# A change to a kernel

A Trainium2 kernel in raw Bass. Each change is traced through the code before it is run; then its result is given, and at the end why.

## The inputs

From the reference program:

~~~python
kernel_name = 'mk_flamingo_gated_d1_seqx_r4_2a2c68'
~~~

The reference program's inputs, by name, type and shape:

~~~text
x: float32 [4, 1024, 256]
ctx_1024: float32 [4, 77, 256]
g_xattn: float32 [1]
g_ffn: float32 [1]
L0_xattn_W_q: float32 [256, 256]
L0_xattn_b_q: float32 [256]
L0_xattn_W_k: float32 [256, 256]
L0_xattn_b_k: float32 [256]
L0_xattn_W_v: float32 [256, 256]
L0_xattn_b_v: float32 [256]
L0_xattn_W_o: float32 [256, 256]
L0_xattn_b_o: float32 [256]
L0_ffn_ln_g: float32 [256]
L0_ffn_ln_b: float32 [256]
L0_ffn_Wr: float32 [256, 7]
L0_ffn_W1: float32 [7, 256, 1024]
L0_ffn_W3: float32 [7, 256, 1024]
L0_ffn_W2: float32 [7, 1024, 256]
L0_ffn_W1s: float32 [256, 1024]
L0_ffn_W3s: float32 [256, 1024]
L0_ffn_W2s: float32 [1024, 256]
~~~

## The kernel

This version passes the check below. Parts that the changes do not touch are left out, as marked.

~~~python
from contextlib import ExitStack
import concourse.bass as bass
import concourse.mybir as mybir
F32 = mybir.dt.float32
F32R = mybir.dt.float32r
I32 = mybir.dt.int32
U32 = mybir.dt.uint32
ALU = mybir.AluOpType
ACT = mybir.ActivationFunctionType
AX = mybir.AxisListType
P = 128
B, S, D = 4, 1024, 256
SK = 77
H, DH = 16, 16
FF = 1024
# ... lines 16 to 18 left out
T = B * S
N = 512
TT = N // P
NB = T // N
KD = D // P
NF = FF // P
NPAIR = H // 2
NG = 2
# ... lines 27 to 29 left out
HALF = CAP // 2
NTT = T // P
NSL = E * NR
WCOLS = KD * FF
PIECE = 512
NPIECE = 3 * WCOLS // PIECE
RING = 4
NSMALL = 10 + KD * E
NQST = 13
XE_BANK = (3, 4, 5, 4)
XT_AT = (6, 8, 10, 12)
TP = 2 * TT
NPAIRS = 3
NPICK = 12
# ... lines 44 to 50 stand in the diff
    def __init__(self, i, c):
        self.i, self.c = i, c
        self.n = i * 2 + c
    def at(self, n):
        return isinstance(self.n, int) and self.n == n
    def next(self):
        return Turn(self.i, 1) if self.c == 0 else Turn(self.i + 1, 0)
    def prev(self):
        return Turn(self.i, 0) if self.c == 1 else Turn(self.i - 1, 1)
def norm(do, b):
    do("stats_x", b)
    do("scale_x", b)
    do("residual", b)
def first_period(do, b):
# ... lines 65 to 98 left out
    do("route_const")
# ... lines 100 to 111 left out
    do("shared_lo", 10, NPIECE)
# ... lines 113 to 119 left out
def second_period(do, b):
# ... lines 121 to 123 left out
    def up(k):
        do("up", f, k)
    def down(k):
        do("down", f, k)
    up(0)
    do("maxima_T", b)
    do("stack_maxima", b)
    up(1)
    do("hidden", f, 1)
# ... lines 133 to 141 left out
    up(2)
    do("attention_hi", b)
    nxt("transpose_x")
    up(3)
# ... lines 146 to 151 left out
    down(0)
    down(1)
    nxt("maxima", 0)
    up(4)
    do("transpose_z", b)
    down(2)
    up(5)
    do("logits", b)
    down(3)
    do("logits_T", b)
    do("pick", b, 0)
    up(6)
    nxt("maxima", 1)
    down(4)
    nxt("maxima", 2)
    down(5)
    nxt("maxima", 3)
    do("pick", b, 1)
    up(7)
    nxt("maxima_T")
    nxt("stack_maxima")
    down(6)
    do("last_hidden", f)
# ... lines 175 to 177 left out
    down(7)
    do("shared_out", f)
def period(do, b):
# ... lines 181 to 184 left out
    def up(k):
        do("up", f, k)
    def down(k):
        do("down", f, k)
# ... lines 189 to 192 left out
    if not odd:
        do("gate_exps", f)
    do("scores", b, 1)
    up(0)
# ... lines 197 to 199 left out
    else:
        do("count", f)
    do("attention_hi", b)
    up(1)
    if not odd:
        do("counted", f)
    nxt("transpose_x")
    up(2)
# ... lines 208 to 212 left out
    do("norm2", b)
    down(0)
    down(1)
    nxt("maxima", 0)
    up(3)
    do("transpose_z", b)
    up(4)
    if not odd:
        do("positions", f)
    down(2)
    do("logits", b)
    up(5)
    do("logits_T", b)
    if odd:
# ... lines 227 to 232 stand in the diff
    nxt("maxima", 2)
    down(4)
    nxt("maxima", 3)
    if b.at(NB - 2):
        do("pick", b, 0)
    if odd or b.at(NB - 2):
        do("pick", b, 1)
    down(5)
    nxt("maxima_T")
    nxt("stack_maxima")
    up(7)
    if not odd:
        do("place", f, 0)
    down(6)
    do("last_hidden", f)
    nxt("first_scores")
# ... lines 249 to 254 stand in the diff
        do("stats_x", n.next())
    down(7)
    do("shared_out", f)
def last_period(do, b):
    f = b.prev()
    def up(n, e=f):
        do("up", e, n)
    def down(n, e=f):
        do("down", e, n)
    do("scores", b, 0)
    do("gate_exps", f)
    do("scores", b, 1)
    up(0)
    do("place", f.prev(), 1)
# ... lines 269 to 317 stand in the diff
            do("first_tokens", 0)
        if k >= 2:
            down(k - 2, b)
    do("last_hidden", b)
    down(NF - 2, b)
    do("first_tokens", 1)
    down(NF - 1, b)
    do("shared_out", b)
class Group:
    def __init__(self, b):
        single = b.at(NB - 2) or b.at(NB - 1)
        self.n = b.n - NB + 2 + NPAIRS if single else b.i
        self.pair = not single
        self.t0 = TT if b.at(NB - 1) else 0
        self.nt = TT if single else TP
        self.tiles = slice(self.t0, self.t0 + self.nt)
        self.placed = b.n if single else b.n - 1
    def choices(self, c):
        return slice(c, c + 1) if self.pair else slice(0, 2)
def token_blocks(eng, steps):
    def do(step, *args):
        if step in steps:
            steps[step](*args)
    start, end = Turn(0, 0), Turn(NB // 2 - 1, 1)
    first_period(do, start)
    second_period(do, start.next())
    with eng.Fori(1, NB // 2 - 1) as i:
        period(do, Turn(i, 0))
# ... lines 346 to 351 stand in the diff
        expert(Turn(i, 1))
    expert(Turn(E // 2 - 1, 0))
    expert(Turn(E // 2 - 1, 1))
    expert(Turn(E // 2, 0))
def has_second_next(e):
    return not (e.at(E - 2) or e.at(E - 1))
def column_tile(p, w):
    return SLOT * (p % 2 * 2 + w)
def place_in_tile(p):
    return p % 4 // 2
def feature_at(h):
    p, w = h // 2, h % 2
# ... lines 364 to 369 stand in the diff
    return 6 if b.at(0) else 4
def logits_T_bank(b):
    return 7 if b.at(0) else 3
def count_bank(b):
    return 4 if b.at(NB - 2) or b.at(NB - 1) else 3
def place_bank(b, c):
    return 3 if c == 1 else 5
def max_banks(b, t):
    if b.at(0):
        return (0, 1, 2) if t % 2 else (3, 4, 5)
    if b.at(1):
        return (3, 4, 5) if t % 2 else (0, 1, 2)
    return 3, 4, 5
def maxT_bank(b):
# ... lines 384 to 398 left out
def build(nc, a, out):
# ... lines 400 to 416 left out
    W1_ = ar(48, 2, 3, WCOLS)
# ... lines 418 to 447 left out
    sil = [af(40, N), af(42, N)]
    xn = af(44, TT, D)
    gf = sb("hidden", [P, 2, N])
    stage = [af(0, WCOLS), af(8, WCOLS)]
# ... lines 452 to 485 left out
    bank = [ctx.enter_context(nc.psum_tensor(f"bank{j}", [P, 512], F32)) for j in range(8)]
# ... lines 487 to 490 left out
    r_oh = sb("one_hots", [P, 2, TP, E])
# ... lines 492 to 506 left out
    def one_hot_rows(b, c):
        g = Group(b)
        return ar(96 if b.at(NB - 1) else 64, TP, RT).rearrange("p (c t) r -> p c t r", t=g.nt)
    def one_hot_values(b, c):
        g = Group(b)
        return ar(100 if b.at(NB - 1) else 68, TP, 3, NSL).rearrange("p (c t) k s -> p c t k s", t=g.nt)
    names = """passed consts_loaded small_loaded ctx_loaded wk_loaded wq_loaded stage_loaded0 stage_loaded1 shared_loaded0 shared_loaded1 shared_loaded2 x_loaded0 x_loaded1 ident_ready zeros_ready ones_ready pool_const
    tanh_done wkq_lo wsplit_hi wsplit_lo tbo_ready ctx_hi ctx_lo wr_hi wr_ready kps_ready k_hi k_lo k_stored vps_ready v_ready
    mv_ready rstd_pre rstd_ready xn_ready xb_ready xT_ready xh_ready xl_ready q_ready qh_ready ql_ready
    qst_loaded qst_rest_loaded kst_loaded kbd_loaded vst_ready m_ready m_done mT_ready mtr_ready
    scores_ready exp_done pv_done pv_read norm_step attn_done ah_ready al_ready oproj_ready x1_ready mv2_ready rstd2_pre rstd2_ready
    z_ready z_stored zT_ready hh_ready hf_ready hl_ready lg_ready lgs_ready lgT_ready lg_low lg_done
    a_ready b_ready sil_done gmul_done gh_ready gl_ready acc_ready acc_done out_stored0 out_stored1
    dve_s1 dve_s2 choose_step slot_step table_step r_onehots r_counts counts_read r_totals rexp_done gates_ready r_const
    oh_row oh_column gate_parts oh_val placed place_added tok_next
    gather_idx gathered0 gathered1 scattered ye_free
    xeT_ready xe_hi xe_f xe_lo sidx_ready gw_ready""".split()
    sig = {n: sem(n) for n in names}
# ... lines 525 to 540 left out
    def matrix(e, m):
        buf = (e.c + m) % 2
        order = [(0, 0), (0, 2), (1, 1)] if buf == 0 else [(0, 1), (1, 0), (1, 2)]
        before = 16 if buf == 0 else 0
        return buf, (e.i * 3 + order.index((e.c, m)) + 1) * 16 + before
# ... lines 546 to 551 left out
    def _(sp):
# ... lines 553 to 564 left out
        def load_shared(h):
            if h >= 3:
                sp.wait_ge(sig["wsplit_lo"], NSTEP0 + 2 * (h - 2))
            if h == 5:
                sp.wait_ge(sig["xT_ready"], 2 * KD)
            m, part = h // 2, h % 2
            kk = wsv[m].shape[1] // 2
            sp.dma_start(sh_stage[h].rearrange("p (k f) -> p k f", k=kk), wsv[m][:, part * kk:(part + 1) * kk])\
# ... lines 573 to 587 left out
        def load_keys(b):
            if b.c == 0:
# ... lines 590 to 599 left out
                for base, part in ((0, 0), (32, 0), (64, 1)):
                    for w in range(2):
                        sp.dma_start(kst[base + 16 * w:base + 16 * w + 16, :, w, :].bitcast(F32), ks[part, w, :, :, bt, :])\
# ... lines 603 to 618 left out
        def store_z(b):
            sp.wait_ge(sig["z_ready"], (b.n + 1) * TT)
            sp.dma_start(z_rows[b.n], zb).then_inc(sig["z_stored"], 16)
            if not (b.at(NB - 2) or b.at(NB - 1)):
                sp.dma_start(xb[b.c], x_rows[b.n + 2]).then_inc(x_loaded[b.c], 16)
        def store_out(b):
            if b.at(NB - 1):
# ... lines 626 to 628 left out
        def load_weights(e):
            for j in range(3):
                sp.wait_ge(sig["wsplit_lo"], (e.n * 3 + 3 + j) * NSTEP0)
                buf, _ = matrix(e, j)
                sp.dma_start(stage[buf].rearrange("p (k f) -> p k f", k=wv[j].shape[2]), wv[j][e.n])\
# ... lines 634 to 637 left out
        def first_weights(b):
            store_z(b)
            if b.at(NB - 1):
                load_weights(Turn(0, 0))
        token_blocks(sp, {"bias_keys": first_keys, "keys": load_keys, "stack": stack_queries,
                          "stack_maxima": stack_maxima, "norm2": first_weights, "more_shared": more_shared,
                          "shared_out": store_out})
        with_experts(sp, expert)
        for c in range(2):
            sp.wait_ge(out_stored[c], 16 * NB // 2 + 16 * c)
        sp.wait_ge(sig["scattered"], 16 * NR * E)
    @block.gpsimd
    def _(pool):
        st = Steps(pool, sig["pool_const"], 0)
        def do(ins):
            st.did(ins)
            st.wait()
        pool.sem_inc(sig["ye_free"], 1)
        pool.sem_inc(sig["wsplit_lo"], 2)
# ... lines 657 to 661 left out
        pool.sem_inc(sig["placed"], 1)
# ... lines 663 to 669 left out
        do(pool.affine_select(out=kneg, in_=kneg.bitcast(F32), compare_op=ALU.not_equal, fill=-1.0, base=0,
                              pattern=[[-1, H], [0, SK]], channel_multiplier=1))
# ... lines 672 to 674 left out
        do(pool.affine_select(out=lower[:, :], in_=mones[:, :], compare_op=ALU.is_gt, fill=0.0, base=0,
                              pattern=[[1, P]], channel_multiplier=-1))
# ... lines 677 to 690 left out
        def weights(first):
            if first < 2:
                return
            for j in range(2, 4):
                pool.wait_ge(sig["wsplit_hi"], j + 1)
                pool.tensor_tensor(wat[:, 1, j], watt_stage[:, j], wat[:, 0, j].bitcast(F32), ALU.subtract)\
                    .then_inc(sig["wsplit_lo"], 1)
            pool.wait_ge(sig["wr_hi"], 1)
            pool.tensor_tensor(wrs[:, :, E:2 * E], wrf, wrs[:, :, 0:E].bitcast(F32), ALU.subtract).then_inc(sig["wr_ready"], 1)
        def split_shared(first, last):
            for n in range(first, last):
                m, col, h = n // NSTEP0, n % NSTEP0 * PIECE, n // 2
                pool.wait_ge(sig["wsplit_hi"], NSTEP0 + n + 1)
                pool.tensor_tensor(W0[:, 1, m, col:col + PIECE], sh_stage[h][:, n % 2 * PIECE:(n % 2 + 1) * PIECE],
                                   W0[:, 0, m, col:col + PIECE].bitcast(F32), ALU.subtract).then_inc(sig["wsplit_lo"], 1)
        def shared_weights():
            split_shared(0, 6)
        def attention_lo(b, half):
            if half == 0:
                return
            for k in range(KD):
                pool.wait_ge(sig["ah_ready"], b.n * KD + k + 1)
                aT = q_of(b)
                pool.tensor_tensor(aT[:, 1, k], att[:, k], aT[:, 0, k].bitcast(F32), ALU.subtract)\
# ... lines 715 to 730 left out
            pool.wait_ge(sig["rstd2_pre"], b.n + 1)
            pool.tensor_tensor(rstd[1][:, :], vs[1][:, :], nhalf[:, :], ALU.pow).then_inc(sig["rstd2_ready"], 1)
        def route_const():
            pool.memset(r_cum[:, :, :, :], 0.0).then_inc(sig["r_const"], 1)
            pool.iota(r_col[:, :], pattern=[[1, NSL]], base=-8 * NR, channel_multiplier=0,
                      allow_small_or_imprecise_dtypes=True).then_inc(sig["r_const"], 1)
            pool.memset(r_tab[:, :, :, :], 0.0).then_inc(sig["r_const"], 1)
            pool.iota(r_em8[:, :], pattern=[[1, E]], base=-8, channel_multiplier=0,
                      allow_small_or_imprecise_dtypes=True).then_inc(sig["r_const"], 1)
            pool.iota(r_tok[:, :, :], pattern=[[0, 2], [P, TP]], base=1, channel_multiplier=1,
                      allow_small_or_imprecise_dtypes=True).then_inc(sig["r_const"], 1)
            pool.iota(r_iota[:, :], pattern=[[1, P]], base=0, channel_multiplier=0,
                      allow_small_or_imprecise_dtypes=True).then_inc(sig["r_const"], 1)
            pool.iota(r_steps[:, :], pattern=[[RT, NR - 1]], base=RT, channel_multiplier=0,
# ... lines 745 to 757 stand in the diff
            nc = 1 if g.pair else 2
            wide = lambda v: v[:, cs, g.tiles].unsqueeze(3).broadcast_to([P, nc, g.nt, NSL])
            v = one_hot_values(b, c)
            pool.wait_ge(sig["oh_column"], n + 1)
            if b.at(1) and c == 0:
                pool.wait_ge(sig["r_const"], 8)
            if g.pair and c == 0:
                pool.wait_ge(sig["tok_next"], g.n + 1)
            pool.tensor_tensor(v[:, :, :, 0], v[:, :, :, 2].bitcast(F32), wide(r_tok), ALU.mult)\
                .then_inc(sig["oh_val"], 1)
            if c == 0:
                pool.wait_ge(sig["gates_ready"], g.n + 2)
                apart(pool)
                pool.tensor_scalar(r_gh[:, :, g.tiles], r_g[:, :, g.tiles], 1.0, None, ALU.mult).then_inc(sig["gate_parts"], 1)
                pool.wait_ge(sig["gate_parts"], g.n * 2 + 3)
                pool.tensor_tensor(r_gl[:, :, g.tiles], r_g[:, :, g.tiles], r_gh[:, :, g.tiles].bitcast(F32), ALU.subtract)\
# ... lines 774 to 778 left out
            pool.tensor_tensor(v[:, :, :, 2], v[:, :, :, 2].bitcast(F32), wide(r_gl), ALU.mult)\
                .then_inc(sig["oh_val"], 1)
            if g.pair and c == 1:
                pool.tensor_scalar(r_tok[:, :, :], r_tok[:, :, :], float(2 * N), None, ALU.add).then_inc(sig["tok_next"], 1)
        def gather(e):
            pool.wait_ge(sig["gather_idx"], e.n + 1)
            apart(pool)
            for t in range(NR):
                pool.indirect_dma_start(xg[e.c][0:RT, t, :], None, zscr,
                                        bass.IndirectOffsetOnAxis(ap=gidx[e.c][0:RT, t:t + 1].bitcast(U32), axis=0))\
                    .then_inc(gathered[e.c], 16)
        def first_gather():
            pool.wait_ge(sig["z_stored"], 16 * NB)
            gather(Turn(0, 0))
# ... lines 793 to 799 stand in the diff
        def expert(e):
            for half in range(2):
                if half == 1 and has_second_next(e):
                    pool.wait_ge(sig["xeT_ready"], (e.n + 1) * 2 * KD)
                    gather(e.next().next())
                pool.wait_ge(sig["acc_done"], T // P + (e.n * 2 + half + 1) * (NR // 2))
                apart(pool)
                for t in range(half * NR // 2, (half + 1) * NR // 2):
                    pool.indirect_dma_start(out2, bass.IndirectOffsetOnAxis(ap=sidx[e.c][0:RT, t:t + 1].bitcast(U32), axis=0),
                                            ye[0:RT, t, :], None, bounds_check=T - 1, oob_is_err=False,
                                            compute_op=ALU.add).then_inc(sig["scattered"], 16)
            pool.wait_ge(sig["scattered"], (e.n + 1) * NR * 16)
            pool.sem_inc(sig["ye_free"], 1)
        with_experts(pool, expert)
    @block.scalar
    def _(act):
        def split_attention(j):
            act.copy(wat[:, 0, j], watt_stage[:, j]).then_inc(sig["wsplit_hi"], 1)
# ... lines 818 to 838 left out
        def split_shared(h):
            act.wait_ge(shared_loaded[h % 3], 16 * (h // 3 + 1))
            for j in range(2):
                m, col = h // 2, (h % 2 * 2 + j) * PIECE
                act.copy(W0[:, 0, m, col:col + PIECE], sh_stage[h][:, j * PIECE:(j + 1) * PIECE])\
                   .then_inc(sig["wsplit_hi"], 1)
# ... lines 845 to 867 left out
        def exps(b, p):
            if b.at(0) and p == 0:
                act.wait_ge(sig["wsplit_lo"], NSTEP0)
# ... lines 871 to 879 left out
        def scores(b, half):
# ... lines 881 to 883 left out
                return
            act.wait_ge(sig["attn_done"], b.n * NG + 1)
            act.copy(q_of(b)[:, 0, 0], att[:, 0]).then_inc(sig["ah_ready"], 1)
        def attention_hi(b):
            act.wait_ge(sig["attn_done"], (b.n + 1) * NG)
            act.copy(q_of(b)[:, 0, 1], att[:, 1]).then_inc(sig["ah_ready"], 1)
        def transpose_z(b):
            for k in range(KD):
                act.wait_ge(sig["zT_ready"], b.n * KD + k + 1)
                act.activation(hTs[b.c][:, 0, k], bank[z_bank(b) + k][:, :], ACT.Identity, bias=lnb[:, k:k + 1],
                               scale=lng[:, k:k + 1]).then_inc(sig["hh_ready"], 1)
        def logits(b):
            act.wait_ge(sig["lg_ready"], b.n + 1)
            act.copy(lgs, bank[logits_bank(b)][0:2 * E, :]).then_inc(sig["lgs_ready"], 1)
# ... lines 898 to 912 stand in the diff
            if j == 0:
# ... lines 914 to 930 stand in the diff
            act.wait_ge(sig["gates_ready"], g.n + 1)
            act.activation(r_e2[:, g.tiles], r_d[:, g.tiles], ACT.Exp).then_inc(sig["rexp_done"], 1)
        def store_last(b):
            if b.at(NB - 1):
                act.wait_ge(sig["acc_done"], NB * TT)
                act.dma_start(out_rows[b.n], x1[b.c]).then_inc(out_stored[b.c], 16)
        def first_tokens(half):
            for g in range(2 * half, 2 * half + 2):
                xe_hi(Turn(0, 0), g)
        token_blocks(act, {"context": context, "weights": weights, "bias_keys": bias_keys, "shared_weights": shared_weights, "shared_hi": shared_hi,
# ... lines 941 to 947 stand in the diff
            for n in range(2 * NF + 1):
                if n >= 1:
                    act.wait_ge(sig["gmul_done"], base + n)
                    act.copy(gT[:, 0, (n - 1) % RING, 0:HALF], gf[:, (n - 1) % 2, 0:HALF]).then_inc(sig["gh_ready"], 1)
                if n < 2 * NF:
                    act.wait_ge(sig["a_ready"], base + n + 1)
                    act.activation(sil[n % 2][:, 0:HALF], bank[2 * (n % 2)][:, 0:HALF], ACT.Silu)\
                       .then_inc(sig["sil_done"], 1)
                if not e.at(E - 1) and n < NPIECE:
                    split_piece(e.next(), n)
                if not e.at(E - 1) and n in XT_AT:
                    xe_hi(e.next(), XT_AT.index(n))
        with_experts(act, expert)
    @block.vector
    def _(dve):
        def context():
            dve.wait_ge(sig["ctx_hi"], 1)
            dve.tensor_tensor(ctx_s[:, 1], ctx_f.rearrange("p k b t -> p k (b t)"), ctx_s[:, 0].bitcast(F32),
                              ALU.subtract).then_inc(sig["ctx_lo"], 1)
        def weights(first):
            if first < 2:
                dve.wait_ge(sig["wsplit_hi"], 2 - first)
                dve.tensor_tensor(wat[:, 1, first], watt_stage[:, first], wat[:, 0, first].bitcast(F32), ALU.subtract)\
                   .then_inc(sig["wkq_lo"], 1)
        def bias_keys():
            for k in range(KD):
                dve.wait_ge(sig["k_hi"], k + 1)
                dve.scalar_tensor_tensor(out=k_s[:, 1, k], in0=bank[k][:, 0:B * SK], scalar=bk[:, k:k + 1],
                                         in1=k_s[:, 0, k].bitcast(F32), op0=ALU.add, op1=ALU.subtract)\
# ... lines 977 to 999 left out
        def scale_x(b):
            if b.at(2):
                dve.wait_ge(sig["wsplit_lo"], 4 * NSTEP0)
# ... lines 1003 to 1005 left out
            for t in range(TT):
                dve.tensor_scalar(xn[:, t], xb[b.c][:, t], mv[0][:, t, 0:1], rstd[0][:, t:t + 1], ALU.subtract, ALU.mult)\
                   .then_inc(sig["xn_ready"], 1)
        def transpose_x(b):
            for k in range(KD):
                dve.wait_ge(sig["xh_ready"], b.n * KD + k + 1)
                dve.tensor_tensor(xT[:, 1, k], bank[6 + k][:, :], xT[:, 0, k].bitcast(F32), ALU.subtract)\
                   .then_inc(sig["xl_ready"], 1)
        def queries_out(b):
            for k in range(KD):
                dve.wait_ge(sig["qh_ready"], b.n * KD + k + 1)
                dve.scalar_tensor_tensor(out=q_of(b)[:, 1, k], in0=bank[queries_bank(b) + k][:, :], scalar=bq[:, k:k + 1],
                                         in1=q_of(b)[:, 0, k].bitcast(F32), op0=ALU.add, op1=ALU.subtract)\
# ... lines 1019 to 1029 left out
        def scores(b, half):
            st = Steps(dve, sig["norm_step"], (b.n * NG + half) * 4)
# ... lines 1032 to 1047 left out
            dve.transpose(att[:, half], normed[:, :]).then_inc(sig["attn_done"], 1)
        def project_out(b):
            st = Steps(dve, sig["dve_s2"], b.n * 7)
            if b.at(0):
                dve.wait_ge(sig["wsplit_lo"], NSTEP0 + 6)
            dve.wait_ge(sig["xb_ready"], (b.n + 1) * TT)
            dve.wait_ge(out_stored[b.c], b.i * 16 + 16 * b.c)
            for t in range(TT):
                dve.wait_ge(sig["oproj_ready"], b.n * TT + (t // 2 * 2 + 2 if b.at(0) else t + 1))
                dve.scalar_tensor_tensor(out=x1[b.c][:, t], in0=bank[project_bank(b, t)][:, project_at(b, t):project_at(b, t) + D],
                                         scalar=tgx[:, 0:1], in1=xb[b.c][:, t], op0=ALU.mult, op1=ALU.add)\
                   .then_inc(sig["x1_ready"], 1)
            dve.wait_ge(sig["x1_ready"], (b.n + 1) * TT)
# ... lines 1061 to 1063 left out
        def norm2(b):
# ... lines 1065 to 1067 left out
            for t in range(TT):
                dve.tensor_scalar(zb[:, t], x1[b.c][:, t], mv[1][:, t, 0:1], rstd[1][:, t:t + 1], ALU.subtract, ALU.mult)\
                   .then_inc(sig["z_ready"], 1)
        def transpose_z(b):
            for k in range(KD):
# ... lines 1073 to 1075 left out
                   .then_inc(sig["hf_ready"], 1)
                dve.wait_ge(sig["hf_ready"], b.n * KD + k + 1)
                dve.tensor_tensor(hTs[b.c][:, 1, k], hf[:, :], hTs[b.c][:, 0, k].bitcast(F32), ALU.subtract)\
                   .then_inc(sig["hl_ready"], 1)
        def logits_T(b):
            dve.wait_ge(sig["lgT_ready"], b.n + 1)
            dve.wait_ge(sig["r_onehots"], b.i)
            parts = bank[logits_T_bank(b)][:, 0:64].rearrange("p (t e) -> p t e", t=TT)
            tiles = slice(b.c * TT, b.c * TT + TT)
            dve.tensor_copy(r_tmp[:, tiles], parts[:, :, E:2 * E]).then_inc(sig["lg_low"], 1)
            dve.wait_ge(sig["lg_low"], b.n + 1)
            dve.tensor_tensor(r_lg[:, tiles], parts[:, :, 0:E], r_tmp[:, tiles], ALU.add).then_inc(sig["lg_done"], 1)
        def hidden_lo(b, f):
            dve.wait_ge(sig["gh_ready"], b.n * NF + f + 1)
# ... lines 1090 to 1096 stand in the diff
            if f >= 2:
                dve.wait_ge(sig["gl_ready"], b.n * NF + f - 1)
            dve.tensor_tensor(gf[:, f % 2], bank[(2 * f + 1) % 3][:, :], sil[f % 2], ALU.mult)\
               .then_inc(sig["gmul_done"], 1)
            last_pieces(b, f)
        def last_hidden(b):
            hidden_lo(b, NF - 1)
        def shared_out(b):
            for t in range(TT):
                dve.wait_ge(sig["acc_ready"], b.n * TT + t // 2 * 2 + 2)
                dve.scalar_tensor_tensor(out=x1[b.c][:, t], in0=bank[6 + t // 2][:, t % 2 * D:t % 2 * D + D],
                                         scalar=tgf[:, 0:1], in1=x1[b.c][:, t], op0=ALU.mult, op1=ALU.add)\
                   .then_inc(sig["acc_done"], 1)
        def choose_steps(g, done):
            first = g.n * NCHOOSE if g.pair else NPAIRS * NCHOOSE + (g.n - NPAIRS) * (NPICK + TT)
            return Steps(dve, sig["choose_step"], first + done)
        def pick(b, c):
# ... lines 1114 to 1116 left out
            def do(ins):
                st.did(ins)
                st.wait()
# ... lines 1120 to 1123 left out
            if c == 0:
# ... lines 1125 to 1128 left out
                dve.wait_ge(sig["counts_read"], g.n)
# ... lines 1130 to 1137 left out
            if c == 1:
                dve.wait_ge(sig["rexp_done"], g.n)
                st.did(dve.tensor_tensor(r_d[:, tiles], r_m[:, 1, tiles], r_m[:, 0, tiles], ALU.subtract))
# ... lines 1141 to 1143 left out
            def do(ins):
                st.did(ins)
                st.wait()
# ... lines 1147 to 1154 left out
        def counted(b):
            g = Group(b)
            dve.wait_ge(sig["r_counts"], g.n + 1)
            dve.tensor_tensor(r_inc[:, :, g.tiles],
                              bank[count_bank(b)][:, 0:2 * g.nt * E].rearrange("p (c t e) -> p c t e", c=2, e=E),
                              r_oh[:, :, g.tiles], ALU.mult).then_inc(sig["counts_read"], 1)
        def positions(b):
            g = Group(b)
            st = Steps(dve, sig["slot_step"], g.n * NPOSITION)
            def do(ins):
                st.did(ins)
                st.wait()
# ... lines 1167 to 1169 left out
            dve.wait_ge(sig["counts_read"], g.n + 1)
            dve.wait_ge(sig["oh_row"], g.placed + 1)
# ... lines 1172 to 1181 left out
            dve.wait_ge(sig["oh_val"], g.placed * 3 + 3)
# ... lines 1183 to 1187 left out
        def one_hots(b, c):
            g = Group(b)
            cs, n = g.choices(c), g.placed + c
# ... lines 1191 to 1194 left out
            dve.wait_ge(sig["placed"], n + 1)
            dve.tensor_tensor(one_hot_values(b, c)[:, :, :, 2], each(r_col[:, :], NSL), wide(r_hi, NSL), ALU.is_equal)\
# ... lines 1197 to 1199 left out
        def table_add(b, c):
            g = Group(b)
            n = g.placed + c
            dve.wait_ge(sig["placed"], n + 2)
# ... lines 1204 to 1208 left out
        def table():
            st = Steps(dve, sig["table_step"], 0)
            def do(ins):
                st.did(ins)
                st.wait()
# ... lines 1214 to 1216 left out
            dve.wait_ge(sig["place_added"], NB + 1)
# ... lines 1218 to 1225 left out
            do(dve.tensor_scalar(r_tab[0:RT, 1, 1], r_tab[0:RT, 1, 0], 0.0, 2.0 * T, ALU.is_lt, ALU.mult))
            do(dve.tensor_tensor(tabs[0:RT, :], r_tab[0:RT, 1, 0], r_tab[0:RT, 1, 1], ALU.add))
        def xe_lo(e, g):
            k, half = g % KD, g // KD
            cols = slice(half * HALF, (half + 1) * HALF)
            ps = bank[XE_BANK[g] if e.at(0) else 7]
            dve.wait_ge(sig["xe_lo"], e.n * 4 + g)
            dve.wait_ge(sig["xe_hi"], e.n * 4 + g + 1)
            dve.tensor_scalar(hf[:, 0:HALF], ps[:, 0:HALF], lng[:, k:k + 1], lnb[:, k:k + 1], ALU.mult, ALU.add)\
               .then_inc(sig["xe_f"], 1)
            dve.wait_ge(sig["xe_f"], e.n * 4 + g + 1)
            dve.tensor_tensor(xe[e.c][:, 1, k, cols], hf[:, 0:HALF], xe[e.c][:, 0, k, cols].bitcast(F32), ALU.subtract)\
               .then_inc(sig["xe_lo"], 1)
        def first_tokens(half):
# ... lines 1240 to 1250 stand in the diff
        token_blocks(dve, {"context": context, "weights": weights, "bias_keys": bias_keys, "values_out": values_out,
                           "stats_x": stats_x, "scale_x": scale_x, "scores": scores, "transpose_x": transpose_x,
                           "project_out": project_out, "queries_out": queries_out, "norm2": norm2, "transpose_z": transpose_z, "logits_T": logits_T,
                           "maxima": maxima, "up": up, "last_hidden": last_hidden, "shared_out": shared_out,
                           "hidden": hidden_lo, "pick": pick, "tally": tally, "counted": counted,
                           "positions": positions, "one_hots": one_hots, "table_add": table_add, "table": table, "first_tokens": first_tokens})
        def index_now(e):
            dve.tensor_copy(sidx[e.c][0:RT, :], tabs[0:RT, bass.ds(e.n * NR, NR)]).then_inc(sig["sidx_ready"], 1)
            dve.tensor_copy(gw[e.c][0:RT, :], tabw[0:RT, bass.ds(e.n * NR, NR)]).then_inc(sig["gw_ready"], 1)
        def split_piece(e, n):
            m, j = n // 4, n % 4
            buf, _ = matrix(e, m)
            dve.wait_ge(sig["wsplit_hi"], e.n * NPIECE + 4 * NSTEP0 + n + 1)
            w = W1_ if e.c == 0 else W0
            cols = slice(j * PIECE, (j + 1) * PIECE)
            dve.tensor_tensor(w[:, 1, m, cols], stage[buf][:, cols], w[:, 0, m, cols].bitcast(F32), ALU.subtract)\
               .then_inc(sig["wsplit_lo"], 1)
        def y_out(e, half):
            if half == 0:
                dve.wait_ge(sig["gw_ready"], e.n + 1)
                dve.wait_ge(sig["ye_free"], e.n + 1)
                for c in range(2):
                    dve.wait_ge(out_stored[c], 16 * NB // 2 + 16 * c)
# ... lines 1274 to 1278 left out
        def expert(e):
            base = NB * NF + e.n * 2 * NF
# ... lines 1281 to 1285 left out
            for n in range(2 * NF + 1):
                if n >= 1:
                    dve.wait_ge(sig["gh_ready"], base + n)
                    dve.tensor_tensor(gT[:, 1, (n - 1) % RING, 0:HALF], gf[:, (n - 1) % 2, 0:HALF],
                                      gT[:, 0, (n - 1) % RING, 0:HALF].bitcast(F32), ALU.subtract)\
                       .then_inc(sig["gl_ready"], 1)
                if n < 2 * NF:
                    dve.wait_ge(sig["b_ready"], base + n + 1)
                    dve.wait_ge(sig["sil_done"], base + n + 1)
                    dve.wait_ge(sig["gl_ready"], base + max(n - 1, 0))
                    dve.tensor_tensor(gf[:, n % 2, 0:HALF], bank[2 * (n % 2) + 1][:, 0:HALF], sil[n % 2][:, 0:HALF],
                                      ALU.mult).then_inc(sig["gmul_done"], 1)
                if not e.at(E - 1) and n < NPIECE:
                    split_piece(e.next(), n)
                if not e.at(E - 1) and n in XT_AT:
                    xe_lo(e.next(), XT_AT.index(n))
                if n == NF + 1:
# ... lines 1303 to 1306 left out
    def _(pe):
# ... lines 1308 to 1319 left out
        def project_values():
            pe.wait_ge(sig["wsplit_lo"], NSTEP0 - 1)
# ... lines 1322 to 1328 left out
        def keep_busy(j, times, bank_free, count):
            pe.wait_ge(sig[bank_free], count)
            for _ in range(times):
                pe.matmul(bank[j][:, 0:P], ident[:, :], ident[:, :], start=True, stop=True)
        def transpose_x(b):
# ... lines 1334 to 1337 left out
            elif not b.at(0):
                pe.wait_ge(sig["attn_done"], b.n * NG)
# ... lines 1340 to 1347 left out
        def queries(b):
# ... lines 1349 to 1351 left out
            elif not b.at(1):
                pe.wait_ge(sig["x1_ready"], b.n * TT - 1)
# ... lines 1354 to 1358 left out
        def maxima(b, t):
# ... lines 1360 to 1372 left out
            else:
                pe.wait_ge(sig["m_done"], b.n * TT + t)
                if t == 0:
                    pe.wait_ge(sig["x1_ready"], b.n * TT)
# ... lines 1377 to 1419 left out
        def first_scores(b):
# ... lines 1421 to 1425 left out
            elif b.at(1):
                pe.wait_ge(sig["gmul_done"], 2)
            else:
                pe.wait_ge(sig["gmul_done"], (b.n - 1) * NF)
# ... lines 1430 to 1438 left out
                pv(b, p - 2)
            if half == 0:
                for q in (4, 5):
                    pe.wait_ge(sig["exp_done"], b.n * NPAIR + q - 1)
                    pair_scores(b, q)
                pv(b, 2)
            else:
                pv(b, NPAIR - 2)
        def project(b):
            pe.wait_ge(sig["al_ready"], (b.n + 1) * KD)
            if b.at(0):
                pe.wait_ge(sig["wsplit_lo"], NSTEP0)
                pe.wait_ge(sig["ql_ready"], 2 * KD)
            elif b.c == 0:
# ... lines 1453 to 1458 stand in the diff
                for k in range(KD):
                    mm = three(bank[project_bank(b, t)][:, project_at(b, t):project_at(b, t) + D], [q_of(b)[:, j, k, t * P:(t + 1) * P] for j in range(2)],
                               [wat[:, j, 3, k] for j in range(2)], k == 0, k == KD - 1)
                mm.then_inc(sig["oproj_ready"], 1)
        def transpose_z(b):
            if b.at(NB - 1):
                pe.wait_ge(sig["counts_read"], NPAIRS + 1)
            elif not b.at(0):
                pe.wait_ge(sig["m_done"], (b.n + 1) * TT + 1)
            for k in range(KD):
                for t in range(TT):
                    if k == 0:
                        pe.wait_ge(sig["z_ready"], b.n * TT + t + 1)
                    mm = pe.transpose(bank[z_bank(b) + k][:, t * P:(t + 1) * P], zb[:, t, k * P:(k + 1) * P], ident[:, :])
# ... lines 1473 to 1478 left out
                for j in range(2):
                    mm = pe.matmul(bank[logits_bank(b)][0:2 * E, :], wrs[:, k, :], hTs[b.c][:, j, k], start=(k + j == 0),
                                   stop=(k + j == 2))
            mm.then_inc(sig["lg_ready"], 1)
        def logits_T(b):
            pe.wait_ge(sig["lgs_ready"], b.n + 1)
            apart(pe)
            for t in range(TT):
                mm = pe.transpose(bank[logits_T_bank(b)][:, 16 * t:16 * t + 2 * E], lgs[:, t * P:(t + 1) * P],
                                  ident[0:2 * E, 0:2 * E])
            mm.then_inc(sig["lgT_ready"], 1)
        def up(b, f):
            if b.at(0) and f == 0:
# ... lines 1492 to 1497 stand in the diff
                    pe.wait_ge(sig["sil_done"], b.n * NF + f)
                for k in range(KD):
                    mm = three(bank[(2 * f + w) % 3][:, :],
                               [W0[:, j, w, k * FF + f * P:k * FF + (f + 1) * P] for j in range(2)],
                               [hTs[b.c][:, j, k] for j in range(2)], k == 0, k == KD - 1)
                mm.then_inc(ready, 1)
        def down(b, f):
            pe.wait_ge(sig["gl_ready"], b.n * NF + f + 1)
            for t in range(TT):
                o = bank[6 + t // 2][:, t % 2 * D:t % 2 * D + D]
                lhs = [gT[:, j, f % RING, t * P:(t + 1) * P] for j in range(2)]
                rhs = [W0[:, j, 2, f * D:(f + 1) * D] for j in range(2)]
                pe.matmul(o, lhs[0], rhs[0], start=(f == 0 and t % 2 == 0), stop=False, skip_group_check=True)
                pe.matmul(o, lhs[0], rhs[1], start=False, stop=False, skip_group_check=True)
                mm = pe.matmul(o, lhs[1], rhs[0], start=False, stop=(f == NF - 1), skip_group_check=True)
                if f == NF - 1:
                    mm.then_inc(sig["acc_ready"], 1)
        def count(b):
# ... lines 1516 to 1522 stand in the diff
            if b.at(NB - 1):
                pe.matmul(bank[3][:, 0:E], mones[:, :], r_cum[:, 0, TP], start=True, stop=True)\
                  .then_inc(sig["r_totals"], 1)
        def place(b, c):
            g = Group(b)
            n = g.placed + c
            pe.wait_ge(sig["oh_row"], n + 2)
            pe.wait_ge(sig["oh_val"], 3 * (n + 2))
            rows, vals = one_hot_rows(b, c), one_hot_values(b, c)
            for j in range(1 if g.pair else 2):
                for t in range(g.nt):
                    mm = pe.matmul(bank[place_bank(b, c)][0:RT, j * NVAL:(j + 1) * NVAL], rows[:, j, t],
                                   vals[:, j, t].rearrange("p k s -> p (k s)"), start=(t == 0), stop=(t == g.nt - 1))
            mm.then_inc(sig["placed"], 1)
        def xpose(e, g):
# ... lines 1538 to 1541 left out
            elif g == 0:
                pe.wait_ge(sig["place_added"], NB + 1)
# ... lines 1544 to 1550 left out
        def first_tokens(half):
            for g in range(2 * half, 2 * half + 2):
                xpose(Turn(0, 0), g)
        token_blocks(pe, {"keep_busy": keep_busy, "project_keys": project_keys, "project_values": project_values, "transpose_x": transpose_x, "queries": queries, "maxima": maxima, "maxima_T": maxima_T,
                          "first_scores": first_scores, "scores": scores, "project": project, "transpose_z": transpose_z, "logits": logits,
                          "logits_T": logits_T, "up": up, "down": down, "count": count, "place": place,
                          "first_tokens": first_tokens})
        def expert(e):
            base = NB * NF + e.n * 2 * NF
            w = W1_ if e.c == 0 else W0
            def down(n):
                half, f = n // NF, n % NF
                pe.wait_ge(sig["gl_ready"], base + n + 1)
                if f == 0:
                    pe.wait_ge(sig["acc_done"], T // P + (e.n * 2 + half) * (NR // 2))
                for t in range(NR // 2):
                    mm = three(bank[4 + t][0:RT, 0:D], [gT[:, j, n % RING, t * RT:(t + 1) * RT] for j in range(2)],
                               [w[:, j, 2, f * D:(f + 1) * D] for j in range(2)], f == 0, f == NF - 1)
                    if f == NF - 1:
                        mm.then_inc(sig["acc_ready"], 1)
            pe.wait_ge(sig["wsplit_lo"], e.n * NPIECE + 4 * NSTEP0 + NPIECE)
            pe.wait_ge(sig["xe_lo"], e.n * 4 + 2)
            pe.wait_ge(sig["gmul_done"], base)
            pe.wait_ge(sig["gmul_done"], NB * NF)
            for n in range(2 * NF):
                half, f = n // NF, n % NF
                if n == 2:
                    pe.wait_ge(sig["xe_lo"], e.n * 4 + 4)
                if n >= 2:
                    pe.wait_ge(sig["gmul_done"], base + n - 1)
                for m, ready in ((0, sig["a_ready"]), (1, sig["b_ready"])):
# ... lines 1582 to 1589 left out
                if n >= 2:
                    down(n - 2)
            down(2 * NF - 2)
            down(2 * NF - 1)
# ... lines 1594 to 1623 left out
~~~

## The check

Each version is built for the chip and then run in the instruction-level simulator with its race detector on. The run must end, and the outputs must be finite and agree with the reference within bounds. A version can fail by a data race, a semaphore race, a deadlock, NaN or inf, wrong values, a read of memory that it has not written, or a refusal by the build. The simulator fills memory that was never written with NaN and refuses most reads of bytes that still belong to an earlier tile.

## Change 1, to the kernel above

~~~diff
--- before.py
+++ after.py
@@ -44,7 +44,6 @@
 NCHOOSE = NPICK + TP
 NPOSITION = 9
 NVAL = 3 * NSL
-POOL_PIECES = 8
 NSTEP0 = WCOLS // PIECE
 MAX_HEADS = ((0, 6), (6, 12), (12, 16))
 class Turn:
@@ -227,6 +226,7 @@
         do("pick", b, 0)
     else:
         do("one_hots", f, 0)
+        do("one_hot_values", f, 0)
     down(3)
     nxt("maxima", 1)
     up(6)
@@ -249,6 +249,7 @@
     if not odd:
         do("table_add", f, 0)
         do("one_hots", f, 1)
+        do("one_hot_values", f, 1)
     if odd or b.at(NB - 2):
         do("tally", b)
     if not b.at(NB - 2):
@@ -269,49 +270,50 @@
     do("table_add", f.prev(), 1)
     do("attention_hi", b)
     up(1)
+    do("count", f)
+    do("counted", f)
+    do("positions", f)
     up(2)
     do("project", b)
     do("project_out", b)
+    do("one_hots", f, 0)
     do("norm2", b)
+    do("one_hot_values", f, 0)
     down(0)
     down(1)
-    do("count", f)
-    do("counted", f)
-    do("positions", f)
-    do("one_hots", f, 0)
     up(3)
+    do("transpose_z", b)
     up(4)
-    do("transpose_z", b)
-    down(2)
+    do("hidden", f, 4)
     do("place", f, 0)
     do("table_add", f, 0)
-    up(5)
+    down(2)
     do("logits", b)
     down(3)
-    up(6)
     do("logits_T", b)
     do("pick", b, 0)
     do("pick", b, 1)
     do("tally", b)
-    do("first_pieces", 0)
+    up(5)
+    do("hidden", f, 5)
     down(4)
+    do("count", b)
+    do("gate_exps", b)
+    do("counted", b)
+    do("positions", b)
+    do("one_hots", b, 0)
+    do("one_hot_values", b, 0)
+    up(6)
     down(5)
     up(7)
-    do("count", b)
-    do("counted", b)
     down(6)
     do("last_hidden", f)
-    do("gate_exps", b)
-    do("positions", b)
-    do("one_hots", b, 0)
-    do("first_pieces", 1)
-    down(7)
-    do("shared_out", f)
-    up(0, b)
     do("place", b, 0)
     do("table_add", b, 0)
     do("table")
-    do("first_pieces", 2)
+    up(0, b)
+    down(7)
+    do("shared_out", f)
     for k in range(1, NF):
         up(k, b)
         if k == NF - 1:
@@ -346,6 +348,8 @@
         period(do, Turn(i, 1))
     period(do, Turn(NB // 2 - 1, 0))
     last_period(do, end)
+def first_pieces(f, lag):
+    return range(max(2 * (f - lag), 0), max(min(2 * (f - lag) + 2, NPIECE), 0))
 def with_experts(eng, expert):
     with eng.Fori(0, E // 2 - 1) as i:
         expert(Turn(i, 0))
@@ -364,6 +368,8 @@
     return h // 8 * P + column_tile(p, w) + place_in_tile(p) * DH
 def pv_bank(b, p):
     return 4 + (p // 2 % 2 if b.at(0) else p // 2)
+def in_order(b, f):
+    return b.at(0) and f == 2 or b.at(NB - 2) and f in (5, 6)
 def queries_bank(b):
     return 6 if b.at(1) else 4
 def logits_bank(b):
@@ -745,13 +751,6 @@
                       allow_small_or_imprecise_dtypes=True).then_inc(sig["r_const"], 1)
             pool.iota(r_slot[:, :], pattern=[[RT, NR]], base=0, channel_multiplier=1,
                       allow_small_or_imprecise_dtypes=True).then_inc(sig["r_const"], 1)
-        def split_pieces(part):
-            for n in range(part * 4, min(part * 4 + 4, POOL_PIECES)):
-                m, j = n // 4, n % 4
-                cols = slice(j * PIECE, (j + 1) * PIECE)
-                pool.wait_ge(sig["wsplit_hi"], 4 * NSTEP0 + n + 1)
-                pool.tensor_tensor(W1_[:, 1, m, cols], stage[matrix(Turn(0, 0), m)[0]][:, cols],
-                                   W1_[:, 0, m, cols].bitcast(F32), ALU.subtract).then_inc(sig["wsplit_lo"], 1)
         def onehot_values(b, c):
             g = Group(b)
             cs, n = g.choices(c), g.placed + c
@@ -793,7 +792,7 @@
             gather(Turn(0, 1))
         token_blocks(pool, {"stats_x": stats_x, "residual": residual, "weights": weights, "shared_weights": shared_weights,
                             "shared_lo": split_shared, "values_out": first_values, "scores": attention_lo, "stack": stationary_values, "norm2": norm2,
-                            "route_const": route_const, "first_pieces": split_pieces, "one_hots": onehot_values,
+                            "route_const": route_const, "one_hot_values": onehot_values,
                             "table": first_gather})
         for c in range(2):
             pool.wait_ge(out_stored[c], 16 * NB // 2 + 16 * c)
@@ -898,15 +897,6 @@
         def hidden_hi(b, f):
             act.wait_ge(sig["gmul_done"], b.n * NF + f + 1)
             act.copy(gT[:, 0, f % RING], gf[:, f % 2]).then_inc(sig["gh_ready"], 1)
-        def up(b, f):
-            if f >= 1 and not (b.at(0) and f == 2):
-                hidden_hi(b, f - 1)
-            act.wait_ge(sig["a_ready"], b.n * NF + f + 1)
-            if f >= 2:
-                act.wait_ge(sig["gmul_done"], b.n * NF + f - 1)
-            act.activation(sil[f % 2], bank[2 * f % 3][:, :], ACT.Silu).then_inc(sig["sil_done"], 1)
-        def last_hidden(b):
-            hidden_hi(b, NF - 1)
         def split_piece(e, n):
             m, j = n // 4, n % 4
             buf, loaded = matrix(e, m)
@@ -914,17 +904,26 @@
                 act.wait_ge(stage_loaded[buf], loaded)
             dst = (W1_ if e.c == 0 else W0)[:, 0, m, j * PIECE:(j + 1) * PIECE]
             act.copy(dst, stage[buf][:, j * PIECE:(j + 1) * PIECE]).then_inc(sig["wsplit_hi"], 1)
+        def up(b, f):
+            if f >= 1 and not in_order(b, f):
+                hidden_hi(b, f - 1)
+            act.wait_ge(sig["a_ready"], b.n * NF + f + 1)
+            if f >= 2:
+                act.wait_ge(sig["gmul_done"], b.n * NF + f - 1)
+            act.activation(sil[f % 2], bank[2 * f % 3][:, :], ACT.Silu).then_inc(sig["sil_done"], 1)
+            if b.at(NB - 1):
+                for n in first_pieces(f, 0):
+                    if n == 8:
+                        act.wait_ge(sig["placed"], NB)
+                    split_piece(Turn(0, 0), n)
+        def last_hidden(b):
+            hidden_hi(b, NF - 1)
         def xe_hi(e, g):
             k, half = g % KD, g // KD
             ps = bank[XE_BANK[g] if e.at(0) else 7]
             act.wait_ge(sig["xeT_ready"], e.n * 4 + g + 1)
             act.activation(xe[e.c][:, 0, k, half * HALF:(half + 1) * HALF], ps[:, 0:HALF], ACT.Identity,
                            bias=lnb[:, k:k + 1], scale=lng[:, k:k + 1]).then_inc(sig["xe_hi"], 1)
-        def first_pieces(part):
-            if part == 2:
-                act.wait_ge(sig["placed"], NB)
-            for n in range(4 * part, 4 * part + 4):
-                split_piece(Turn(0, 0), n)
         def gate_exps(b):
             g = Group(b)
             act.wait_ge(sig["r_onehots"], g.n + 1)
@@ -941,7 +940,7 @@
                            "hidden": hidden_hi, "first_scores": first_scores, "scores": scores, "attention_hi": attention_hi,
                            "transpose_x": transpose_x, "queries_out": queries_out, "maxima_T": maxima_T,
                            "transpose_z": transpose_z, "logits": logits, "up": up, "last_hidden": last_hidden,
-                           "gate_exps": gate_exps, "first_pieces": first_pieces,
+                           "gate_exps": gate_exps,
                            "first_tokens": first_tokens, "shared_out": store_last})
         def expert(e):
             base = NB * NF + e.n * 2 * NF
@@ -1090,7 +1089,7 @@
             dve.tensor_tensor(gT[:, 1, f % RING], gf[:, f % 2], gT[:, 0, f % RING].bitcast(F32), ALU.subtract)\
                .then_inc(sig["gl_ready"], 1)
         def up(b, f):
-            if f >= 1 and not (b.at(0) and f == 2):
+            if f >= 1 and not in_order(b, f):
                 hidden_lo(b, f - 1)
             dve.wait_ge(sig["b_ready"], b.n * NF + f + 1)
             dve.wait_ge(sig["sil_done"], b.n * NF + f + 1)
@@ -1240,11 +1239,11 @@
             for g in range(2 * half, 2 * half + 2):
                 xe_lo(Turn(0, 0), g)
         def last_pieces(b, f):
-            if b.at(NB - 1) and 1 <= f <= NPIECE - POOL_PIECES:
-                n = POOL_PIECES + f - 1
+            if not b.at(NB - 1):
+                return
+            for n in first_pieces(f, 1):
                 m, j = n // 4, n % 4
                 cols = slice(j * PIECE, (j + 1) * PIECE)
-                dve.wait_ge(sig["wsplit_lo"], 4 * NSTEP0 + n)
                 dve.wait_ge(sig["wsplit_hi"], 4 * NSTEP0 + n + 1)
                 dve.tensor_tensor(W1_[:, 1, m, cols], stage[matrix(Turn(0, 0), m)[0]][:, cols],
                                   W1_[:, 0, m, cols].bitcast(F32), ALU.subtract).then_inc(sig["wsplit_lo"], 1)
@@ -1453,6 +1452,8 @@
                 pe.wait_ge(sig["counts_read"], b.i)
             elif not b.at(1):
                 pe.wait_ge(sig["place_added"], b.n)
+            if b.at(NB - 1):
+                pe.wait_ge(sig["counts_read"], NPAIRS + 1)
             for t in range(TT):
                 if t >= 3 and not b.at(0):
                     pe.wait_ge(sig["x1_ready"], b.n * TT + t - 2)
@@ -1492,6 +1493,8 @@
                 pe.wait_ge(sig["wsplit_lo"], 4 * NSTEP0)
                 pe.wait_ge(sig["hl_ready"], KD)
             for w, ready in ((0, sig["a_ready"]), (1, sig["b_ready"])):
+                if w == 0 and b.at(NB - 1) and f == 0:
+                    pe.wait_ge(sig["gmul_done"], b.n * NF)
                 if w == 0 and f >= 2:
                     pe.wait_ge(sig["gmul_done"], b.n * NF + f - 1)
                 if w == 1 and f >= 1:
@@ -1516,7 +1519,7 @@
             g = Group(b)
             pe.wait_ge(sig["r_onehots"], g.n + 1)
             if b.at(NB - 2):
-                pe.wait_ge(sig["x1_ready"], NB * TT)
+                pe.wait_ge(sig["attn_done"], NB * NG)
             o = bank[count_bank(b)][:, 0:2 * g.nt * E]
             pe.matmul(o, lower[:, :], r_oh[:, :, g.tiles], start=True, stop=False)
             pe.matmul(o, mones[:, :], r_cum[:, :, g.tiles], start=False, stop=True).then_inc(sig["r_counts"], 1)
~~~

### Trace

1. The diff, hunk by hunk:
 - `POOL_PIECES` goes.
 - `period` gains `one_hot_values` after each `one_hots`.
 - `last_period` reorders count, counted, positions, one-hots, place and gate work, and gains `hidden`. `up(0, b)` now precedes `down(7)`.
 - `first_pieces(f, lag)` and `in_order` are new.
 - Pool loses `split_pieces`, and `onehot_values` gets its own step name.
 - ACT splits two pieces per `up` of turn NB-1. It waits `placed` at piece 8.
 - DVE `up` skips by `in_order`. `last_pieces` now covers all pieces and loses its `wsplit_lo` wait.
 - PE `project` gains `counts_read` NPAIRS+1, `up` gains `gmul_done`, and `count` waits `attn_done` in place of `x1_ready`.

2. Step names. NB = 4096/512 = 8, so b has n=7 and f has n=6. Is every `one_hots` still matched by Pool work? There are two in `period` and two in `last_period` (f and b), each followed by `one_hot_values`. Pool's dictionary has the new key and `onehot_values(b, c)` takes the same arguments. No orphan.

3. Piece ranges. WCOLS = 2*1024 = 2048, PIECE 512, NSTEP0 = 4, NPIECE = 12.
 - ACT, lag 0: f=0 gives 0,1; f=3 gives 6,7; f=5 gives 10,11; f=6 gives range(12,12); f=7 gives range(14,12), empty.
 - DVE, lag 1: f=0 gives range(0,0); f=1 gives 0,1; f=6 gives 10,11; f=7 gives range(12,12).
 - All 12 are done on both engines, each once. `wsplit_hi` reaches 28 and `wsplit_lo` reaches 16+12 = 28, which `expert` on PE awaits.

4. Can the dropped `wsplit_lo` wait let different increments meet one wait? Pool's increments end with `split_shared`. DVE waits `wsplit_lo` 16 in `scale_x` at turn 2, long before its own first increment. After that DVE alone increments, in order. Closed.

5. Stage reuse. SP loads matrix 2 after `wsplit_lo` (0+3+2)*4 = 20, which is DVE piece 3, in `up(2, b)`. That piece needs `wsplit_hi` 20 from ACT `up(1, b)`. ACT piece 8, in `up(4, b)`, needs the load of matrix 2. DVE piece 8 comes in `up(5, b)`. SP's `store_out(f)` sits behind this load, but no step before `up(2, b)` waits for that store. There is no cycle.

6. Pieces against the one-hots. Taking the printed `ar` offsets as KiB, W1_ starts at 48 and is 48 KiB long. Hi matrix 2 is then 64 to 72 and lo matrix 0 begins at 72. Turn f's rows are at 64 and its values at 68, perhaps running a little past 72. ACT writes piece 8 only after `act.wait_ge(sig["placed"], NB)`. `placed` starts at 1 and place n makes it n+2, so 8 means place(f) is done. DVE piece 0 writes lo matrix 0 without that wait, but DVE's `table_add(f, 0)` earlier waits `placed` n+2 = 8. Both are ordered after the reads. Turn b's one-hots are at 96 and 100, beyond W1_.

7. `hidden` and `in_order`. For f: `up(4)` does hidden 3, then `hidden` 4, `up(5)` skips, `hidden` 5, `up(6)` skips, `up(7)` does 6, `last_hidden` does 7. Each occurs once, on ACT and DVE alike. gT slot 0 at hidden 4 was last read by down(0). Hidden 4 needs gmul of f=4, hence `b_ready` of up(4), issued after down(0). The Trainium skill states that MATMULs start and complete in program order. Slots 1, 2, 3 close through down 1 before up 5, down 2 before up 6, down 3 before up 7. Turn b's slot 0 closes through down(4, f) before up(0, b), and slot 3 through down(7, f) before up(3, b).

8. `up(0, b)` before `down(7, f)`. Its bank is 0, which up(7, f) used with (14+1)%3 = 0. The new wait `gmul_done` 7*8 = 56 covers the read. Bank 1 was last used at f=6, count 55. ACT writes sil[0] after `last_hidden`, which waits 56. DVE writes gf[0] after hidden 6. Banks 6 and 7: down(0, b) waits `gl_ready` 57, produced in DVE `up(1, b)`, after `shared_out(f)`. Closed.

9. count(f) is moved ahead of project(b). Does bank 4 still hold attention data? `pv_bank` gives 4 to 7, and DVE finishes with them before `attn_done` 16 = NB*NG, which PE awaits. The old `x1_ready` wait would have been circular here and is gone. counted(f) raises `counts_read` to g.n+1 = 4. `project(b)` waits for NPAIRS+1 = 4, so any use of bank 4 there is ordered. DVE runs counted(f) before project_out(b), so no cycle.

10. place(f, 0) writes bank 5. It waits `oh_row` 8 and `oh_val` 24. Pool's values follow norm2 on Pool and need from DVE only `oh_column` and `gates_ready` 5, which depend on positions and one-hots placed earlier on DVE. Could `transpose_z(b)` still be using bank 5? `z_bank` is left out, and neither order has an extra wait from place to those reads. PE issues transpose_z before place in both orders, which does not order place after those reads; this rests on the left-out `z_bank`. Project's readers of bank 5 are covered, since PE waited `z_ready` in transpose_z.

11. count(b) waits `r_onehots` 5, produced by DVE after transpose_z and logits_T. Thus banks 4 and 3 are read: z through `hh_ready` and DVE's own reads, logits through `lgs_ready`. place(b) in bank 5 waits `oh_row` 9, raised by one_hots(b) after table_add(f) on DVE. Closed.

12. positions(b) waits `oh_val` 7*3+3 = 24, which is values(f), so shared scratch is free. gate_exps(b) follows pick and tally on DVE, and needs `gates_ready` 5 from turn f. Pool values(b) need 6 from positions(b). Order on ACT: up 5, hidden 5, gate_exps. On DVE: tally, up 5, hidden 5, counted. On PE: up 5, down 4, count. Every wait points backward.

13. The earlier write of turn b's rows at 96 depends on arena lines left out. DVE has passed `lgT_ready` 8, which follows PE's attention and z work and ACT's logits copy. No printed earlier user of that space is left unordered. The earlier gather also has a destination not shown. Its start still follows `gather_idx` and `z_stored` 128.

14. Weighing: no printed line gives a fault. The riskiest new access is `up(0, b)` writing bank 0 before down(7, f), closed by `pe.wait_ge(sig["gmul_done"], b.n * NF)`. Next is count(f) in bank 4, closed by `attn_done` 16 and by the new wait in `project`. What remains is aliasing in left-out arena lines and the left-out `z_bank`. The forecast is a pass.

Verdict before the run: it passes the check (chance of passing: 80 in 100).

### Result

The version passed the check. It also gave the right result on a Trainium2 chip.

## Why change 1 passed

A near version failed with a data race:

~~~text
PsumBankConflict: PSUM bank conflict (core 0): PE WRITE(bank0) and the earlier DVE READ(bank0) both use PSUM bank 0, partitions 0-31, and nothing orders them: the earlier instruction is DVE instruction #831 and engine PE is only synchronized with DVE instructions through #830.
Prior Instruction I-3861 : DVE TensorTensor wait:S[gl_ready]>=54 out=[dt.float32@hidden_set+512:[[1024, 128], [1, 512]]] in=[dt.float32@bank0_set:[[512, 128], [1, 512]], dt.float32@float_data_set+10752:[[12288, 128], [1, 512]]] op=AluOpType.mult  update:S[gmul_done]++1
[cut]
~~~

From that version to this one:

~~~diff
--- before.py
+++ after.py
@@ -1494,4 +1494,6 @@
                 pe.wait_ge(sig["hl_ready"], KD)
             for w, ready in ((0, sig["a_ready"]), (1, sig["b_ready"])):
+                if w == 0 and b.at(NB - 1) and f == 0:
+                    pe.wait_ge(sig["gmul_done"], b.n * NF)
                 if w == 0 and f >= 2:
                     pe.wait_ge(sig["gmul_done"], b.n * NF + f - 1)
~~~

The easiest place to break is `up(0, b)`, which now stands before `down(7)` and `shared_out` of turn f. Its first product goes to bank (2*0+0)%3 = 0. Turn 6's last product on DVE, at f=7, reads bank (2*7+1)%3 = 0. Before the change, `down(7)` stood in front and waited `gl_ready` 6*8+8 = 56, which DVE reaches only after that read. In the new order the nearest earlier wait of this kind is the one in `down(6)`, for `gl_ready` 55. DVE raises it in `up(7)`, just before the multiply of f=7.

The near version lacks only the two added lines. Its message names the pair: PE writes bank0, the earlier DVE #831, the multiply with `gl_ready` >= 54 (48+7-1), reads bank0, and PE is synchronized only through #830. That #830 is the `hidden_lo` subtract of f=6 is likely; the message does not name it.

The rule comes from the message: two engines using the same PSUM bank and partitions must be ordered. The Trainium skill's PSUM page agrees and calls an overlap a hardware error. `pe.wait_ge(sig["gmul_done"], b.n * NF)` waits for 7*8 = 56, the increment of that very multiply. It also covers bank 1, last read by the multiply that makes the count 55. No wait cycle arises, since DVE reaches 56 from `up(7)`, issued earlier on PE.

The trace in hindsight. The forecast was right. Step 8 decided it: it found the reuse of bank 0, the last reader at f=7 and the wait for 56, which is exactly the pair in the near version's message. 

Step 6 assumed that the arena offsets are KiB. Step 10 rested on the left-out `z_bank`, and step 13 on left-out arena lines and the gather's destination. The pass settles those for the simulator's check, and the chip result was right in the run made; neither shows the left-out lines themselves.

To carry over. When a matmul on a rotating PSUM bank is moved ahead of a step whose wait had covered the bank's last reader, compute the bank of the previous turn's last read and find a wait that covers that read, such as one on that reader's own increment, before the new write.
